# Start-up reordering of an attention and mixture-of-experts layer: query-weight centring moved first, value projection, store and reload split by batch

A Trainium2 kernel in raw Bass, reviewed for correctness before it was run.

## The reference

~~~python
import numpy as np
import jax
import jax.numpy as jnp
def _softmax(x, axis=-1):
    return jax.nn.softmax(x, axis=axis)
def _gelu(x):
    return jax.nn.gelu(x, approximate=True)
def _silu(x):
    return jax.nn.silu(x)
def _sigmoid(x):
    return jax.nn.sigmoid(x)
def _layernorm(x, axis=-1, eps=1e-05):
    m = jnp.mean(x, axis=axis, keepdims=True)
    v = jnp.var(x, axis=axis, keepdims=True)
    return (x - m) / jnp.sqrt(v + eps)
def _scatter_add(tgt, idx, src, axis=0):
    return tgt.at[idx].add(src)
def _segment_sum(src, seg, n):
    return jax.ops.segment_sum(src, seg, n)
kernel_name = 'mk_xattn_ffn_d1_seqx_r4_cc687d'
def setup_inputs(seed: int=0):
    np.random.seed(seed)
    _w = jnp.asarray
    def _rec_inputs():
        import jax
        import jax.numpy as jnp
        _rk = jax.random.key(seed)
        x = -0.0002928 + 1 * jax.random.normal(jax.random.fold_in(_rk, 1), (2, 1024, 256), jnp.float32)
        _lenS = 1024 - jax.random.randint(jax.random.fold_in(_rk, 7), (2,), 0, max(1, 1024 // 4) + 1, jnp.int32)
        _lenS2 = 77 - jax.random.randint(jax.random.fold_in(_rk, 8), (2,), 0, max(1, 77 // 4) + 1, jnp.int32)
        _ctx_1024P = jax.random.normal(jax.random.fold_in(_rk, 11), (2, 16, 256), jnp.float32)
        _ctx_1024c = jax.random.dirichlet(jax.random.fold_in(_rk, 511), 0.3 * jnp.ones((16,), jnp.float32), (2, 77))
        _ctx_1024t = jnp.einsum('bsk,bkd->bsd', _ctx_1024c, _ctx_1024P)
        _ctx_1024t = _ctx_1024t * jax.lax.rsqrt(jnp.mean(jnp.square(_ctx_1024t)) + 1e-12) * 0.953939
        ctx_1024 = 2.81802e-05 + 1.00001 * (_ctx_1024t + 0.3 * jax.random.normal(jax.random.fold_in(_rk, 611), (2, 77, 256), jnp.float32))
        return (x, ctx_1024)
    x, ctx_1024 = _rec_inputs()
    def _L0_xattn_setup():
        import jax, jax.numpy as jnp
        import numpy as np
        D_MODEL = 256
        N_HEADS = 16
        HEAD_DIM = D_MODEL // N_HEADS
        key = jax.random.key(seed)
        k1, k2, k3, k4, k5, k6 = jax.random.split(key, 6)
        B, T_q, T_kv = (4, 256, 1024)
        s = 1.0 / np.sqrt(D_MODEL)
        return {'query': jax.random.normal(k1, (B, T_q, D_MODEL), dtype=jnp.float32), 'kv_source': jax.random.normal(k2, (B, T_kv, D_MODEL), dtype=jnp.float32), 'w_q': jax.random.normal(k3, (D_MODEL, D_MODEL), dtype=jnp.float32) * s, 'w_k': jax.random.normal(k4, (D_MODEL, D_MODEL), dtype=jnp.float32) * s, 'w_v': jax.random.normal(k5, (D_MODEL, D_MODEL), dtype=jnp.float32) * s, 'w_o': jax.random.normal(k6, (D_MODEL, D_MODEL), dtype=jnp.float32) * s}
    _L0_xattn_all = _L0_xattn_setup()
    _L0_xattn_in = {k: v for k, v in _L0_xattn_all.items() if k in ('w_q', 'w_k', 'w_v', 'w_o')}
    del _L0_xattn_all
    def _L0_ffn_setup():
        import jax, jax.numpy as jnp
        import numpy as np
        NUM_EXPERTS = 8
        TOP_K = 2
        ROUTE_SCALE = 1.0
        DIM = 256
        HID = 256
        B, S = (2, 1024)
        key = jax.random.key(seed)
        ks = jax.random.split(key, 9)
        sc = 0.05
        return {'x': jax.random.normal(ks[0], (B, S, DIM), dtype=jnp.float32), 'gate_w': jax.random.normal(ks[1], (NUM_EXPERTS, DIM), dtype=jnp.float32) * sc, 'w1': jax.random.normal(ks[2], (NUM_EXPERTS, HID, DIM), dtype=jnp.float32) * sc, 'w2': jax.random.normal(ks[3], (NUM_EXPERTS, DIM, HID), dtype=jnp.float32) * sc, 'w3': jax.random.normal(ks[4], (NUM_EXPERTS, HID, DIM), dtype=jnp.float32) * sc, 'sw1': jax.random.normal(ks[5], (HID, DIM), dtype=jnp.float32) * sc, 'sw2': jax.random.normal(ks[6], (DIM, HID), dtype=jnp.float32) * sc, 'sw3': jax.random.normal(ks[7], (HID, DIM), dtype=jnp.float32) * sc, 'expert_bias': jnp.zeros((NUM_EXPERTS,), dtype=jnp.float32)}
    _L0_ffn_all = _L0_ffn_setup()
    _L0_ffn_in = {k: v for k, v in _L0_ffn_all.items() if k in ('gate_w', 'w1', 'w2', 'w3', 'sw1', 'sw2', 'sw3', 'expert_bias')}
    del _L0_ffn_all
    return {'x': x, 'ctx_1024': ctx_1024, 'L0_xattn_w_q': _L0_xattn_in['w_q'], 'L0_xattn_w_k': _L0_xattn_in['w_k'], 'L0_xattn_w_v': _L0_xattn_in['w_v'], 'L0_xattn_w_o': _L0_xattn_in['w_o'], 'L0_ffn_gate_w': _L0_ffn_in['gate_w'], 'L0_ffn_w1': _L0_ffn_in['w1'], 'L0_ffn_w2': _L0_ffn_in['w2'], 'L0_ffn_w3': _L0_ffn_in['w3'], 'L0_ffn_sw1': _L0_ffn_in['sw1'], 'L0_ffn_sw2': _L0_ffn_in['sw2'], 'L0_ffn_sw3': _L0_ffn_in['sw3'], 'L0_ffn_expert_bias': _L0_ffn_in['expert_bias']}
def reference(x, ctx_1024, L0_xattn_w_q, L0_xattn_w_k, L0_xattn_w_v, L0_xattn_w_o, L0_ffn_gate_w, L0_ffn_w1, L0_ffn_w2, L0_ffn_w3, L0_ffn_sw1, L0_ffn_sw2, L0_ffn_sw3, L0_ffn_expert_bias):
    import jax
    import jax.numpy as jnp
    def _L0_xattn_ref(query, kv_source, w_q, w_k, w_v, w_o):
        import jax, jax.numpy as jnp
        import numpy as np
        D_MODEL = 256
        N_HEADS = 16
        HEAD_DIM = D_MODEL // N_HEADS
        B, T_q, _ = query.shape
        T_kv = kv_source.shape[1]
        q = (query @ w_q.T).reshape(B, T_q, N_HEADS, HEAD_DIM)
        k = (kv_source @ w_k.T).reshape(B, T_kv, N_HEADS, HEAD_DIM)
        v = (kv_source @ w_v.T).reshape(B, T_kv, N_HEADS, HEAD_DIM)
        scale = HEAD_DIM ** (-0.5)
        attn = jax.nn.softmax(jnp.einsum('bqhd,bkhd->bhqk', q, k) * scale, axis=-1)
        out = jnp.einsum('bhqk,bkhd->bqhd', attn, v).reshape(B, T_q, D_MODEL)
        return out @ w_o.T
    def _L0_ffn_ref(x, gate_w, w1, w2, w3, sw1, sw2, sw3, expert_bias):
        import jax, jax.numpy as jnp
        import numpy as np
        NUM_EXPERTS = 8
        TOP_K = 2
        ROUTE_SCALE = 1.0
        DIM = 256
        HID = 256
        B, S = (2, 1024)
        bs, slen, dim = x.shape
        xf = x.reshape(-1, dim)
        scores = jax.nn.sigmoid((xf @ gate_w.T).astype(jnp.float32))
        _, sel = jax.lax.top_k(scores + expert_bias[None, :], TOP_K)
        top_scores = jnp.take_along_axis(scores, sel, axis=1) * ROUTE_SCALE
        flat_sel = sel.reshape(-1)
        order = jnp.argsort(flat_sel, stable=True)
        scores_sorted = top_scores.reshape(-1)[order]
        tok_idx = order // TOP_K
        expert_ids = flat_sel[order]
        routed = xf[tok_idx]
        routed = (routed.astype(jnp.float32) * scores_sorted[:, None]).astype(x.dtype)
        out_r = jnp.zeros_like(routed)
        for e in range(NUM_EXPERTS):
            m = (expert_ids == e)[:, None]
            h = jax.nn.silu(routed @ w1[e].T) * (routed @ w3[e].T)
            out_r = out_r + jnp.where(m, h @ w2[e].T, jnp.zeros((), routed.dtype))
        shared = jax.nn.silu(xf @ sw1.T) * (xf @ sw3.T) @ sw2.T
        out_r = (out_r.astype(jnp.float32) * scores_sorted[:, None]).astype(x.dtype)
        out = shared.at[tok_idx].add(out_r)
        return out.reshape(bs, slen, dim)
    x = x + _L0_xattn_ref(_layernorm(x, axis=-1), ctx_1024, L0_xattn_w_q, L0_xattn_w_k, L0_xattn_w_v, L0_xattn_w_o)
    x = x + _L0_ffn_ref(_layernorm(x, axis=-1), L0_ffn_gate_w, L0_ffn_w1, L0_ffn_w2, L0_ffn_w3, L0_ffn_sw1, L0_ffn_sw2, L0_ffn_sw3, L0_ffn_expert_bias)
    return x
_drawn_inputs = setup_inputs
def setup_inputs(seed=0):
    import zlib
    import numpy as np
    out = dict(_drawn_inputs(seed))
    spreads = {'L0_ffn_expert_bias': (0.0, 0.1)}
    factors = {}
    for name, (base, spread) in spreads.items():
        noise = np.random.default_rng([zlib.crc32(name.encode()), seed]).standard_normal(out[name].shape)
        drawn = base * np.exp(spread * noise) if base else spread * noise
        out[name] = jnp.asarray(drawn.astype(out[name].dtype))
    for name, factor in factors.items():
        out[name] = (out[name] * factor).astype(out[name].dtype)
    return out
~~~

## The kernel before

This version passed the check below.

Parts that the change does not touch are left out, as marked.

~~~python
import numpy as np
import concourse.bass as bass
from concourse import mybir
F32 = mybir.dt.float32
F32R = mybir.dt.float32r
BF16 = mybir.dt.bfloat16
I32 = mybir.dt.int32
U32 = mybir.dt.uint32
ALU = mybir.AluOpType
ACT = mybir.ActivationFunctionType
AXX = mybir.AxisListType.X
P = 128
BATCH, SEQ, DIM = 2, 1024, 256
KEYS, HEADS = 77, 16
HD = DIM // HEADS
TOKENS = BATCH * SEQ
TILES = TOKENS // P
TILES_PER_BATCH = SEQ // P
KT = DIM // P
EXPERTS, TOPK = 8, 2
EPS = 1e-5
BANK = 512
HEADS_PER_BANK = 4
BANK_COLS = HEADS_PER_BANK * KEYS
HALF_COLS = HEADS * KEYS // 2
CHUNKS = -(-HEADS * KEYS // P)
WHOLE_CHUNKS, CHUNK_REST = divmod(HEADS * KEYS, P)
PCOLS = CHUNKS * P
VHEADS = 3
VN = CHUNKS * VHEADS
VW = VHEADS * HD
HV = HD + 1
VALUE_SPLIT = 8
SPLIT_FROM, SPLIT_PARTS = 2, (3, 3, 3, 3, 3, 3, 3, 2, 2, 2)
SCATTERS = {10: (0,), 11: (1,), 12: (2, 3), 14: (4, 5), 15: (6, 7)}
SHARED_SPLIT = {12: (0, 1), 14: (2, 3)}
SPLIT_BESIDE = {2: 6, 3: 7, 4: 8, 13: 9, 17: 10, 21: 11, 25: 12, 48: 13, 49: 14, 50: 15}
HOME = (2, 3, 0, 1, 4, 5, 2, 3, 4, 5, 2, 3, 4, 5, 2, 3)
UP = 2 * DIM
EW = KT * UP + KT * DIM
REGION = TOKENS + P
EXPERT, SCORE, ID_EVEN, ID_ODD = DIM, DIM + 2, DIM + 4, DIM + 5
ROW = DIM + 6
ROW_BUFS = 8
LIST_BUFS = 4
RESULTS = TOPK * TOKENS
TILES_B = TOPK * TOKENS // P + EXPERTS - 1
PART = 512
PARTS = (EXPERTS + 1) * EW // PART
PART_ORDER = tuple(range(EXPERTS * EW // PART, PARTS)) + tuple(range(EXPERTS * EW // PART))
SHARED_PARTS = EW // PART
STAGES = 4
PIECE = 256
GROUPS = ((0, 4), (4, 4), (8, 2), (10, 2), (12, 2), (14, 2))
PROJECTED = (8, 12, 14, 15, 16, 16)
EARLY = 9
ITEMS = TILES + TILES_B
LAST_EXPERT = EARLY + TILES_B - 1
POOL_SUMS = 4
SUM_GROUPS = ((0, 2), (2, 2), (4, 2), (6, 2), (8, 1), (9, 2), (11, 2), (13, 2), (15, 1))
LOGIT_COL, COUNT_COL = DIM, DIM + 32
RANK_COL, PEAK_COL = DIM, DIM
TABLE_LINKS = 13
WARM_UP = 7
TURNED_BANK = (0, 2, 3)
# ... lines 66 to 72 left out
CHOICE, MASKS, PLACES = 4, 5, 6
# ... lines 74 to 97 left out
def layer_kernel(nc, x, xt, ctxt, wqt, wkt, wvt, wot, gatet, bias, wffn, out):
    def sb(name, n, dt=F32):
        return nc.alloc_sbuf_tensor(name, [P, n], dt)
    lists = nc.dram_tensor("lists", [EXPERTS * REGION + P, ROW], F32, kind="Internal").ap()
    results = nc.dram_tensor("results", [RESULTS + 2 * P, DIM], F32, kind="Internal").ap()
    resid = sb("resid", TILES * DIM)
    value_rows = nc.dram_tensor("value_rows", [BATCH, HEADS * KEYS, HD], F32, kind="Internal").ap()
# ... lines 105 to 178 left out
    psum = nc.alloc_psum_tensor("psum", [P, 8 * BANK], F32)
    bank = [psum[:, n * BANK:(n + 1) * BANK] for n in range(8)]
    o_b, q_b, a_b, r_b = bank[4:8]
    hidden_b, ht_b, y_b = (bank[1], bank[0]), bank[3], bank[2]
    score_view = (psum[:, 0:4 * BANK].rearrange("p (g c) -> p g c", g=4)[:, :, 0:BANK_COLS]
                  .rearrange("p g (h k) -> p g h k", k=KEYS))
    s = {name: nc.alloc_semaphore(name) for name in (
        "x0_in x1_in x2_in x3_in xt0_in xt1_in xt2_in xt3_in ctx_in wk_in wq_in wv_in wo_in gate_in bias_in "
        "w_in0 w_in1 w_in2 w_in3 split_hi split_lo "
        "filled masked pads_done k_ps k_high k_low k_masked head_rows v_ps v_out v_stored v_in0 v_in1 v_done "
        "mean_ps centred "
        "ln1_step rstd1_done q_ps q_high q_low s_ps maxed peak_ps peak_out shifted exped pt_ps pt_out "
        "pv_ps inv_done normed at_ps at_out o_ps x1_done ln2_step rstd2_done xn2_done "
# ... lines 192 to 197 left out
    b_in, b_out = [s[f"b_in{n}"] for n in range(LIST_BUFS)], [s["b_out0"], s["b_out1"]]
    c_in = [s[f"c_in{n}"] for n in range(len(SUM_GROUPS))]
    links_of = [2 + 2 * n + 6 for _, n in GROUPS]
    links_before = [sum(links_of[:g]) for g in range(len(GROUPS))]
    with nc.Block() as block:
        @block.sync
        def _(sp):
            x_tiles = x.rearrange("(t p) d -> p t d", p=P)
            resid_tiles = resid[:, :].rearrange("p (t d) -> p t d", d=DIM)
            xt_tiles, turned = xt.rearrange("p (t d) -> p t d", d=DIM), v3(x_t[:, :], TILES)
            sp.dma_start(wk, wkt).then_inc(s["wk_in"], 16)
            sp.dma_start(turned[:, 0:1, :], xt_tiles[:, 0:1, :]).then_inc(s["xt0_in"], 16)
            sp.dma_start(resid_tiles[:, 0:1, :], x_tiles[:, 0:1, :]).then_inc(s["x0_in"], 16)
            sp.dma_start(turned[:, 1:3, :], xt_tiles[:, 1:3, :]).then_inc(s["xt1_in"], 16)
            sp.dma_start(resid_tiles[:, 1:3, :], x_tiles[:, 1:3, :]).then_inc(s["x1_in"], 16)
            sp.wait_ge(s["v_stored"], 16)
            sp.wait_ge(s["filled"], 17)
            for b in range(BATCH):
                to = v3(v_rows[b], CHUNKS)
                sp.dma_start(to[:, 0:WHOLE_CHUNKS, :], value_rows[b, 0:WHOLE_CHUNKS * P, :]
                             .rearrange("(c p) d -> p c d", p=P)).then_inc(s[f"v_in{b}"], 16)
                sp.dma_start(to[0:CHUNK_REST, WHOLE_CHUNKS, :],
                             value_rows[b, WHOLE_CHUNKS * P:, :]).then_inc(s[f"v_in{b}"], 16)
            sp.dma_start(turned[:, 3:9, :], xt_tiles[:, 3:9, :]).then_inc(s["xt2_in"], 16)
            sp.dma_start(wo[:, :], wot).then_inc(s["wo_in"], 16)
            sp.dma_start(resid_tiles[:, 3:9, :], x_tiles[:, 3:9, :]).then_inc(s["x2_in"], 16)
            for n, part in enumerate(PART_ORDER):
                if n == STAGES:
                    sp.dma_start(turned[:, 9:, :], xt_tiles[:, 9:, :]).then_inc(s["xt3_in"], 16)
                    sp.dma_start(resid_tiles[:, 9:, :], x_tiles[:, 9:, :]).then_inc(s["x3_in"], 16)
                need(sp, s["split_lo"], (n - STAGES + 1) * (PART // PIECE))
                sp.dma_start(w_stage[:, cols(n % STAGES, PART)],
                             wffn[:, cols(part, PART)]).then_inc(w_in[n % STAGES], 16)
            sp.wait_ge(s["pads_done"], 4)
            sp.dma_start(lists[EXPERTS * REGION:, :], pad_rows[:, :]).then_inc(s["pad_out"], 16)
            sp.wait_ge(s["counted"], 1)
            for e in range(EXPERTS):
                n_rows = sp.value_load(counts_i[0:1, e:e + 1])
                sp.dma_start(lists[bass.ds(n_rows + e * REGION, P), :], pad_rows[:, :]).then_inc(s["pad_out"], 16)
            sp.wait_ge(s["table_step"], TABLE_LINKS)
            sp.wait_ge(s["pad_out"], 16 * (EXPERTS + 1))
            for n in range(ROW_BUFS):
# ... lines 240 to 258 left out
        def _(pool):
            fills = ((ident, 0.0), (head_of, 1.0), (mean_of, 1.0 / DIM), (val_mask, 1.0), (upper, 1.0), (ones, 1.0),
                     (silu_table, 0.0), (ones_e, 1.0), (minus_half, -0.5), (row_max, 0.0), (v_rows0, 0.0), (act_s, 0.0))
            for t, value in fills:
                pool.memset(t[:, :], value).then_inc(s["filled"], 1)
            pool.memset(probs[:, HEADS * KEYS:PCOLS], 0.0).then_inc(s["filled"], 1)
            for t, pitch, n in ((iota_e, 1, EXPERTS), (iota_m, P, TILES), (iota_j, 1, TILES_B)):
                pool.iota(t[:, :], pattern=[[pitch, n]], base=0, channel_multiplier=0,
                          allow_small_or_imprecise_dtypes=True).then_inc(s["filled"], 1)
            pool.iota(ids[:, :], pattern=[[P * TOPK, TILES]], base=0, channel_multiplier=TOPK,
                      allow_small_or_imprecise_dtypes=True).then_inc(s["filled"], 1)
            pool.wait_ge(s["filled"], 17)
            def cut(t, op, fill, base, pattern, per_partition):
                pool.affine_select(out=t, in_=t, compare_op=op, fill=fill, base=base, pattern=[pattern],
# ... lines 273 to 313 left out
            def low_part(n):
                pool.wait_ge(s["split_hi"], n + 1)
                for piece in range(PART // PIECE):
                    to = bass.ds(PART_ORDER[n] * PART + piece * PIECE, PIECE)
                    of = bass.ds((n % STAGES) * PART + piece * PIECE, PIECE)
                    pool.tensor_tensor(w_lo[:, to], w_stage[:, of], w_hi[:, to].bitcast(F32),
                                       ALU.subtract).then_inc(s["split_lo"], 1)
            query_scale(0)
            for i in range(TILES):
# ... lines 323 to 343 left out
            for j in range(TILES_B):
                par = j % 2
                pool.wait_ge(s["b_y"], j + 1)
                pool.indirect_dma_start(
                    results, bass.IndirectOffsetOnAxis(ap=place[:, j:j + 1], axis=0),
                    y_rows[:, cols(par)], None).then_inc(b_out[par], 16)
            for g in range(POOL_SUMS):
                t, tiles = SUM_GROUPS[g]
                rows_b = sum_tiles[:, t:t + tiles, :]
                pool.wait_ge(c_in[g], 16)
                for u in range(tiles):
                    pool.tensor_tensor(x2_t[:, cols(t + u)], rows_b[:, u, 0:DIM], rows_b[:, u, DIM:],
                                       ALU.add).then_inc(s["c_pool"], 1)
        @block.scalar
        def _(act):
            act.dma_start(ctx_t, ctxt).then_inc(s["ctx_in"], 16)
            act.dma_start(wq[:, :], wqt).then_inc(s["wq_in"], 16)
            act.dma_start(wv, wvt).then_inc(s["wv_in"], 16)
            act.dma_start(gate[:, :], gatet).then_inc(s["gate_in"], 16)
            act.dma_start(bias_b[:, :], bias.partition_broadcast(P)).then_inc(s["bias_in"], 16)
            def copied(to, source, ready, value, done):
                act.wait_ge(s[ready], value)
                act.activation(to, source, ACT.Copy).then_inc(s[done], 1)
            act.wait_ge(s["k_ps"], 1)
            act.activation(k_raw_hi, r_b[:, 0:2 * BATCH * KEYS], ACT.Copy,
                           scale=float(HD) ** -0.5).then_inc(s["k_high"], 1)
            def peaks(i):
                copied(peak_t[:, :], q_b[:, PEAK_COL:PEAK_COL + P], "peak_ps", i + 1, "peak_out")
            def exponentials(i, g):
                if g == 0:
                    act.wait_ge(s["shifted"], i + 1)
                    act.wait_ge(s["rstd1_done"], i + 1)
# ... lines 376 to 378 left out
            def probs_out(i, g):
                n = min(BANK, PCOLS - BANK * g)
                copied(probs_t[:, BANK * g:BANK * g + n], bank[TURNED_BANK[g]][:, 0:n], "pt_ps", 3 * i + g + 1, "pt_out")
            def high_parts(parts):
                for n in parts:
# ... lines 384 to 386 left out
            def tokens_t(t):
                copied(x2_t[:, cols(t)], r_b[:, 0:DIM], "t2_ps", t + 1, "t2_out")
            def logits(t):
                g = group_ending(t)
                if g is not None:
                    act.wait_ge(s["gate_ps"], t + 1)
                    n = GROUPS[g][1] * EXPERTS
                    act.activation(th[:, 0:n], r_b[:, LOGIT_COL:LOGIT_COL + n], ACT.Tanh,
                                   scale=0.5).then_inc(s["tanh_g"], 1)
            def normed_rows(t):
# ... lines 397 to 422 left out
            def step_b(n):
                copied(h_hi[:, :], ht_b[:, 0:DIM], "b_ht_ps", n + 1, "b_h_high")
                if n + 3 < ITEMS and shared_tile(n + 3) is None:
                    x_high(n + 3 - EARLY)
                if n + 2 < ITEMS:
                    silu(n + 2)
                beside = split_beside(n)
                if beside is not None:
                    shared_high(beside)
                if shared_tile(n) is None:
                    j = n - EARLY
                    act.wait_ge(s["b_y_ps"], n + 1)
                    need(act, b_out[j % 2], (j - j % 2) * 8)
                    act.activation(y_rows[:, cols(j % 2)], y_b[:, 0:DIM], ACT.Copy,
                                   scale=share[:, j:j + 1]).then_inc(s["b_y"], 1)
            copied(q_hi[:, :], q_b[:, 0:DIM], "q_ps", 1, "q_high")
            copied(v_raw, o_b[0:KEYS, 0:BATCH * DIM], "v_ps", 1, "v_out")
            act.wait_ge(s["v_out"], 1)
            act.dma_start(value_rows.rearrange("b (h k) d -> k b h d", k=KEYS),
                          v_raw.rearrange("k (b h d) -> k b h d", b=BATCH, d=HD)).then_inc(s["v_stored"], 16)
            for i in range(TILES):
                if live(i - 3):
                    normed_rows(i - 3)
                if live(i - 4):
                    tokens_t(i - 4)
                high_parts(parts_at(i)[:2])
                for t in SHARED_SPLIT.get(i, ()):
                    shared_high(t)
                peaks(i)
                high_parts(parts_at(i)[2:])
                exponentials(i, 0)
                exponentials(i, 1)
                if live(i + 1):
                    copied(q_hi[:, :], q_b[:, 0:DIM], "q_ps", i + 2, "q_high")
                if live(i - 4):
                    logits(i - 4)
                if live(i - 1):
                    copied(attn_t[:, :], a_b[:, 0:DIM], "at_ps", i, "at_out")
                probs_out(i, 0)
                probs_out(i, 1)
                probs_out(i, 2)
            tokens_t(TILES - 4)
            normed_rows(TILES - 3)
            act.activation(silu_table[:, :], silu_table[:, :], ACT.Silu)
            shared_high(4)
            shared_high(5)
            tokens_t(TILES - 3)
            silu(0)
            normed_rows(TILES - 2)
            copied(attn_t[:, :], a_b[:, 0:DIM], "at_ps", TILES, "at_out")
            logits(TILES - 3)
            tokens_t(TILES - 2)
            silu(1)
            copied(h_hi[:, :], ht_b[:, 0:DIM], "b_ht_ps", 1, "b_h_high")
            normed_rows(TILES - 1)
            silu(2)
            tokens_t(TILES - 1)
            logits(TILES - 1)
            copied(h_hi[:, :], ht_b[:, 0:DIM], "b_ht_ps", 2, "b_h_high")
            silu(3)
            for n in range(2, ITEMS):
                step_b(n)
        @block.vector
        def _(dve):
            tt, stt, ts = dve.tensor_tensor, dve.scalar_tensor_tensor, dve.tensor_scalar
            def values(b):
                dve.wait_ge(s[f"v_in{b}"], 32)
                to = v3(vals[:, cols(b, VN * HV)], VN)
                source = v3(v_rows[b], CHUNKS)
                for h in range(VHEADS):
                    tt(to[:, h::VHEADS, 0:HD], source, val_mask[:, h::VHEADS].unsqueeze(2)
                       .to_broadcast([P, CHUNKS, HD]), ALU.mult).then_inc(s["v_done"], 1)
                dve.tensor_copy(to[:, :, HD:HV], val_mask[:, :].unsqueeze(2)).then_inc(s["v_done"], 1)
            def keys(b):
                for half in range(2):
# ... lines 498 to 514 left out
            def residual(t):
                x1 = resid[:, cols(t)]
                dve.wait_ge(s["o_ps"], t + 1)
                tt(x1, x1, a_b[:, 0:DIM], ALU.add).then_inc(s["x1_done"], 1)
                dve.wait_ge(s["x1_done"], t + 1)
                dve.bn_stats(stats2[:, :], x1).then_inc(s["ln2_step"], 1)
# ... lines 521 to 527 left out
            def divided(t):
                heads = v3(o_b[:, 0:HEADS * HV], HEADS)
                dve.wait_ge(s["pv_ps"], t + 1)
                dve.reciprocal(row_inv[:, :].unsqueeze(2), heads[:, :, HD:HV]).then_inc(s["inv_done"], 1)
                dve.wait_ge(s["inv_done"], t + 1)
                tt(v3(attn[:, :], HEADS), heads[:, :, 0:HD],
                   row_inv[:, :].unsqueeze(2).to_broadcast([P, HEADS, HD]), ALU.mult).then_inc(s["normed"], 1)
            def query_low(t):
                dve.wait_ge(s["q_high"], t + 1)
                tt(q_lo[:, :], q_b[:, 0:DIM], q_hi[:, :].bitcast(F32), ALU.subtract).then_inc(s["q_low"], 1)
            def route_choice(g):
                n, done, w = GROUPS[g][1], links_before[g], GROUPS[g][1] * EXPERTS
# ... lines 540 to 545 left out
                tt(v3(ranked[:, 0:w], n), v3(score[:, 0:w], n),
                   bias_b[:, :].unsqueeze(1).to_broadcast([P, n, EXPERTS]), ALU.add).then_inc(step, 1)
                dve.wait_ge(step, done + 2)
                for u in range(n):
# ... lines 550 to 582 left out
            def ranks_picked(g):
                first, n = GROUPS[g]
                w = n * EXPERTS
                hot = onehot[:, 0:2 * w].rearrange("p (t k e) -> p t k e", t=n, k=TOPK)
                to = picked_r[:, 0:2 * w].rearrange("p (t k e) -> p t k e", t=n, k=TOPK)
                dve.wait_ge(s["rank_ps"], g + 1)
                tt(to, hot, v3(a_b[:, RANK_COL:RANK_COL + w], n).unsqueeze(2)
                   .to_broadcast([P, n, TOPK, EXPERTS]), ALU.mult).then_inc(s["rank_read"], 1)
            def placed(g):
                first, n = GROUPS[g]
                slot, w = first % ROW_BUFS, n * EXPERTS
                meta = rows[:, slot * ROW:(slot + n) * ROW].rearrange("p (t c) -> p t c", t=n)
                to = picked_r[:, 0:2 * w].rearrange("p (t k e) -> p t k e", t=n, k=TOPK)
                dve.tensor_copy(meta[:, :, EXPERT:EXPERT + TOPK], v3(chosen[:, 0:n * TOPK], n)).then_inc(s["place_step"], 1)
                dve.wait_ge(s["rank_read"], g + 1)
                dve.tensor_reduce(v3(ranks2[:, 0:n * TOPK], n), to, axis=AXX, op=ALU.add).then_inc(s["place_step"], 1)
                dve.tensor_copy(meta[:, :, ID_EVEN:ID_ODD + 1],
                                ids[:, first:first + n].unsqueeze(2).to_broadcast([P, n, 2])).then_inc(s["place_step"], 1)
                dve.wait_ge(s["place_step"], 4 * g + 3)
                stt(dest_f[:, 0:n * TOPK], chosen[:, 0:n * TOPK], float(REGION), ranks2[:, 0:n * TOPK],
                    ALU.mult, ALU.add).then_inc(s["place_step"], 1)
                dve.wait_ge(s["place_step"], 4 * g + 4)
                dve.tensor_copy(dest[:, first * TOPK:(first + n) * TOPK],
                                dest_f[:, 0:n * TOPK]).then_inc(s["dest_done"], 1)
            def shared_low(t):
                dve.wait_ge(s["x2_high"], t + 1)
                tt(shared_lo[t], x2_t[:, cols(t)], shared_hi[t].bitcast(F32),
                   ALU.subtract).then_inc(s["x2_low"], 1)
            dve.wait_ge(s["masked"], 1)
            dve.tensor_reduce(head_row[:, :], ident[:, :].rearrange("p (g j) -> p j g", g=4)[:, 0:HEADS_PER_BANK, :],
                              axis=AXX, op=ALU.add).then_inc(s["head_rows"], 1)
            dve.wait_ge(s["head_rows"], 1)
            ts(v3(of_head[:, :], HEADS_PER_BANK), head_row[:, :].unsqueeze(2)
               .to_broadcast([P, HEADS_PER_BANK, KEYS]), -1.0, None, ALU.mult).then_inc(s["head_rows"], 1)
            dve.wait_ge(s["k_high"], 1)
            stt(k_raw_lo, r_b[:, 0:2 * BATCH * KEYS], float(HD) ** -0.5, k_raw_hi.bitcast(F32),
                ALU.mult, ALU.subtract).then_inc(s["k_low"], 1)
            dve.wait_ge(s["mean_ps"], 1)
            tt(v3(wq_c[:, :], KT), v3(wq[:, :], KT), a_b[:, 0:DIM].unsqueeze(1).to_broadcast([P, KT, DIM]),
               ALU.subtract).then_inc(s["centred"], 1)
            dve.wait_ge(s["masked"], 4)
            dve.wait_ge(s["k_low"], 1)
            keys(0)
            query_low(0)
            stats_first(0)
            stats_mean(0)
            stats_variance(0)
            for i in range(TILES):
                dve.wait_ge(s["s_ps"], i + 1)
                if i == 0:
                    dve.wait_ge(s["filled"], 17)
                dve.tensor_reduce(v3(row_max[:, :], 4)[:, :, 0:HEADS_PER_BANK], score_view,
                                  axis=AXX, op=ALU.max).then_inc(s["maxed"], 1)
                if live(i - 2):
                    residual(i - 2)
# ... lines 638 to 653 left out
                if i == 0:
                    dve.wait_ge(s["masked"], 4 + 2 * CHUNKS)
                    values(0)
                if i == 1:
                    keys(1)
                    values(1)
                if placing is not None:
                    placed(placing)
# ... lines 662 to 666 left out
            def x_low(j):
                par = j % 2
                dve.wait_ge(s["b_x_high"], j + 1)
                tt(x2_lo[:, cols(par)], q_b[:, 0:DIM], x2_hi[:, cols(par)].bitcast(F32),
                   ALU.subtract).then_inc(s["b_x_low"], 1)
            def hidden(n):
                par = n % 2
# ... lines 674 to 676 left out
                if shared_tile(n) is not None:
                    tt(to, act_s[:, :], up, ALU.mult).then_inc(s["b_hid"], 1)
                else:
                    j = n - EARLY
                    stt(to, up, share[:, j:j + 1], act_s[:, :], ALU.mult, ALU.mult).then_inc(s["b_hid"], 1)
            def h_low(n):
                dve.wait_ge(s["b_h_high"], n + 1)
                tt(h_lo[:, :], ht_b[:, 0:DIM], h_hi[:, :].bitcast(F32), ALU.subtract).then_inc(s["b_h_low"], 1)
            def shared_added(n):
                dve.wait_ge(s["b_y_ps"], n + 1)
                acc = resid[:, cols(shared_tile(n))]
                tt(acc, acc, y_b[:, 0:DIM], ALU.add).then_inc(s["b_added"], 1)
            def mine(j):
                buf = j % LIST_BUFS
# ... lines 691 to 694 left out
            def my_share(j):
# ... lines 696 to 699 left out
                a += (ID_EVEN, ID_ODD)[j % 2]
                tt(place[:, j:j + 1], list_rows[:, a:a + 1], is_mine[:, 1:2], ALU.add).then_inc(s["b_share"], 1)
                dve.wait_ge(s["b_share"], 2 * (j + 1))
                tt(share[:, j:j + 1], shares[:, 0:1], shares[:, 1:2], ALU.add).then_inc(s["b_meta"], 1)
            def step_b(n):
                h_low(n)
# ... lines 706 to 745 left out
            dve.wait_ge(s["counts_ps"], 1)
            dve.tensor_copy(counts_i[:, :], r_b[:, COUNT_COL:COUNT_COL + EXPERTS]).then_inc(s["counted"], 1)
            dve.tensor_copy(counts[:, :], r_b[:, COUNT_COL:COUNT_COL + EXPERTS]).then_inc(table, 1)
            ranks_picked(last)
            placed(last)
# ... lines 751 to 754 left out
            tt(v3(over[:, :], EXPERTS), counts[:, :].unsqueeze(2).to_broadcast([P, EXPERTS, TILES]),
               iota_m[:, :].unsqueeze(1).to_broadcast([P, EXPERTS, TILES]), ALU.is_gt).then_inc(table, 1)
            step_b(3)
            dve.wait_ge(table, 2)
# ... lines 759 to 763 left out
            tt(v3(passed, TILES_B), iota_j[:, :].unsqueeze(2).to_broadcast([P, TILES_B, EXPERTS]),
               end_tile[:, :].unsqueeze(1).to_broadcast([P, TILES_B, EXPERTS]), ALU.is_ge).then_inc(table, 1)
            step_b(4)
            dve.wait_ge(table, 5)
            dve.tensor_reduce(expert_f[:, :], v3(passed, TILES_B), axis=AXX, op=ALU.add).then_inc(table, 1)
            tt(v3(passed_n, TILES_B), v3(passed, TILES_B),
               n_tiles[:, :].unsqueeze(1).to_broadcast([P, TILES_B, EXPERTS]), ALU.mult).then_inc(table, 1)
            dve.wait_ge(table, 7)
            dve.tensor_reduce(before_f[:, :], v3(passed_n, TILES_B), axis=AXX, op=ALU.add).then_inc(table, 1)
            dve.wait_ge(table, 8)
            tt(row_f[:, :], iota_j[:, :], before_f[:, :], ALU.subtract).then_inc(table, 1)
            dve.wait_ge(table, 9)
            ts(before_f[:, :], expert_f[:, :], float(REGION), None, ALU.mult).then_inc(table, 1)
# ... lines 777 to 781 left out
            def summed(g):
                t, tiles = SUM_GROUPS[g]
                acc, rows_b = v3(resid[:, :], TILES)[:, t:t + tiles, :], sum_tiles[:, t:t + tiles, :]
                if g < POOL_SUMS:
                    dve.wait_ge(s["c_pool"], t + tiles)
                    dve.wait_ge(s["b_added"], t + tiles)
                    tt(acc, acc, v3(x2_t[:, :], TILES)[:, t:t + tiles, :], ALU.add).then_inc(s["c_sum"], 1)
                    return
                dve.wait_ge(c_in[g], 16)
                dve.wait_ge(s["b_added"], t + tiles)
                tt(acc, acc, rows_b[:, :, 0:DIM], ALU.add).then_inc(s["c_first"], 1)
                dve.wait_ge(s["c_first"], g - POOL_SUMS + 1)
                tt(acc, acc, rows_b[:, :, DIM:], ALU.add).then_inc(s["c_sum"], 1)
            for n in range(5, ITEMS):
                step_b(n)
                if n >= ITEMS - 2:
                    summed(n - (ITEMS - 2))
            for g in range(2, len(SUM_GROUPS)):
                summed(g)
        @block.tensor
        def _(pe):
            mm = pe.matmul
            def product(to, stationary, moving, start=True, stop=True, group=True):
                (ah, al), (bh, bl) = stationary, moving
                mm(to, ah, bl, start=start, stop=False, skip_group_check=not group)
                mm(to, al, bh, start=False, stop=False, skip_group_check=not group)
                return mm(to, ah, bh, start=False, stop=stop and group, skip_group_check=not group)
            def transposed(to, source):
                for kt in range(KT):
                    last = pe.transpose(to[:, cols(kt, P)], source[:, cols(kt, P)], ident[:, :])
                return last
            def values():
                pe.wait_ge(s["wv_in"], 16)
                for b in range(BATCH):
                    for kt in range(KT):
                        last = mm(o_b[0:KEYS, cols(b)], ctx_t[:, cols(kt * BATCH + b, KEYS)], wv[:, cols(kt)],
                                  start=kt == 0, stop=kt == KT - 1)
                last.then_inc(s["v_ps"], 1)
            def queries(t):
                first_of = {0: "xt0_in", 1: "xt1_in", 3: "xt2_in", 9: "xt3_in"}
                if t in first_of:
                    pe.wait_ge(s[first_of[t]], 16)
                need(pe, s["q_low"], t)
                for half in range(2):
                    for kt in range(KT):
                        last = mm(q_b[:, cols(half, P)], wq_c[:, kt * DIM + half * P:kt * DIM + (half + 1) * P],
                                  x_t[:, t * DIM + kt * P:t * DIM + (kt + 1) * P], start=kt == 0, stop=kt == KT - 1)
                last.then_inc(s["q_ps"], 1)
            def scores(t):
                batch = t // TILES_PER_BATCH
                pe.wait_ge(s["q_low"], t + 1)
                if t % TILES_PER_BATCH == 0:
# ... lines 834 to 845 left out
            def shifted(t):
# ... lines 847 to 849 left out
                for g in range(4):
                    tile = slice(32 * g, 32 * (g + 1))
                    last = mm(bank[g][:, 0:BANK_COLS], peak_t[tile, :], of_head[tile, :], start=False, stop=True,
                              skip_group_check=True)
                last.then_inc(s["shifted"], 1)
# ... lines 855 to 871 left out
            def attn_transposed(t):
                pe.wait_ge(s["normed"], t + 1)
                need(pe, s["x1_done"], t)
                transposed(a_b, attn).then_inc(s["at_ps"], 1)
            def projected(t):
                if t == 0:
                    pe.wait_ge(s["wo_in"], 16)
                pe.wait_ge(s["at_out"], t + 1)
                for kt in range(KT):
                    last = mm(a_b[:, 0:DIM], attn_t[:, cols(kt, P)], wo[:, cols(kt)],
                              start=kt == 0, stop=kt == KT - 1)
                last.then_inc(s["o_ps"], 1)
            def normed_transposed(t):
# ... lines 885 to 888 left out
                slot = t % ROW_BUFS
                transposed(r_b, rows[:, slot * ROW:slot * ROW + DIM]).then_inc(s["t2_ps"], 1)
            def gates(t):
                if t == 0:
                    pe.wait_ge(s["gate_in"], 16)
                pe.wait_ge(s["t2_out"], t + 1)
                a = LOGIT_COL + (t - GROUPS[group_of(t)][0]) * EXPERTS
                for kt in range(KT):
                    last = mm(r_b[:, a:a + EXPERTS], x2_t[:, t * DIM + kt * P:t * DIM + (kt + 1) * P],
                              gate[:, cols(kt, EXPERTS)], start=kt == 0, stop=kt == KT - 1)
                last.then_inc(s["gate_ps"], 1)
            def ranks(g):
# ... lines 901 to 903 left out
                pe.wait_ge(s["route_step"], links_before[g] + links_of[g])
                mm(a_b[:, RANK_COL:RANK_COL + w], upper[:, :], mask[:, first * EXPERTS:first * EXPERTS + w],
                   start=True, stop=False)
                if g:
                    mm(v3(a_b[:, RANK_COL:RANK_COL + w], n), ones[:, :],
                       mask_sum[:, cols(g, EXPERTS)].unsqueeze(1).to_broadcast([P, n, EXPERTS]),
                       start=False, stop=False)
                for u in range(n - 1):
                    left = n - 1 - u
                    last = mm(v3(a_b[:, RANK_COL + (u + 1) * EXPERTS:RANK_COL + w], left), ones[:, :],
                              mask[:, cols(first + u, EXPERTS)].unsqueeze(1).to_broadcast([P, left, EXPERTS]),
                              start=False, stop=u == n - 2)
                last.then_inc(s["rank_ps"], 1)
            def counted():
                mm(r_b[:, COUNT_COL:COUNT_COL + EXPERTS], ones[:, :],
                   mask_sum[:, cols(len(GROUPS), EXPERTS)]).then_inc(s["counts_ps"], 1)
            pe.wait_ge(s["filled"], 3)
            for _ in range(WARM_UP):
                mm(bank[0][:, 0:P], mean_of[:, :], mean_of[:, :])
            pe.wait_ge(s["ctx_in"], 16)
            pe.wait_ge(s["wk_in"], 16)
            for half in range(2):
                for kt in range(KT):
                    last = mm(r_b[:, cols(half, BATCH * KEYS)],
                              wk[:, kt * DIM + half * P:kt * DIM + (half + 1) * P],
                              ctx_t[:, cols(kt, BATCH * KEYS)], start=kt == 0, stop=kt == KT - 1)
            last.then_inc(s["k_ps"], 1)
            pe.wait_ge(s["wq_in"], 16)
            for kt in range(KT):
                last = mm(a_b[:, 0:DIM], mean_of[:, :], wq[:, cols(kt)], start=kt == 0, stop=kt == KT - 1)
            last.then_inc(s["mean_ps"], 1)
            pe.wait_ge(s["centred"], 1)
            queries(0)
            values()
            for i in range(TILES):
                scores(i)
                if live(i - 1):
                    attended(i - 1, 0, VALUE_SPLIT)
                if i == 0:
                    pe.wait_ge(s["masked"], 1)
                    pe.wait_ge(s["filled"], 17)
                peaks(i)
                if live(i - 1):
                    attended(i - 1, VALUE_SPLIT, CHUNKS)
                shifted(i)
                g = group_ending(i - PLACES)
                if g is not None:
                    ranks(g)
                if live(i + 1):
                    queries(i + 1)
                if live(i - 4):
                    gates(i - 4)
                pe.wait_ge(s["exped"], 2 * i + 1)
                probs_transposed(i, 0, 4)
                if live(i - 1):
                    attn_transposed(i - 1)
                pe.wait_ge(s["exped"], 2 * i + 2)
                probs_transposed(i, 4, CHUNKS)
                if live(i - 3):
                    normed_transposed(i - 3)
                if live(i - 1):
                    projected(i - 1)
            def rows_transposed(j):
                need(pe, s["b_x_low"], j)
                pe.wait_ge(b_in[j % LIST_BUFS], 16 * (j // LIST_BUFS + 1))
                transposed(q_b, list_rows[:, cols(j % LIST_BUFS, ROW)]).then_inc(s["b_t_ps"], 1)
# ... lines 970 to 974 left out
            def gate_up(n, column):
# ... lines 976 to 979 left out
                else:
                    pe.wait_ge(s["x2_low"], t + 1)
                    x = shared_hi[t], shared_lo[t]
                for kt in range(KT):
                    last = product(hidden_b[n % 2], [v[:, cols(kt, P)] for v in x],
                                   [v[:, bass.ds(column + kt * UP, UP)] for v in (w_hi, w_lo)],
                                   start=kt == 0, stop=kt == KT - 1)
                last.then_inc(s["b_h_ps"], 1)
            ahead = [EXPERTS * EW]
# ... lines 989 to 991 left out
            def down(n, column):
                pe.wait_ge(s["b_h_low"], n + 1)
                for kt in range(KT):
                    last = product(y_b[:, 0:DIM], [v[:, cols(kt, P)] for v in (h_hi, h_lo)],
                                   [v[:, bass.ds(column + KT * UP + kt * DIM, DIM)] for v in (w_hi, w_lo)],
# ... lines 997 to 1041 left out
_OUT = ((BATCH, SEQ, DIM), "float32")
# ... lines 1043 to 1045 left out
def kernel(**inputs):
# ... lines 1047 to 1070 left out
    args = [nc.dram_tensor(n, v.shape, mybir.dt.from_np(v.dtype), kind="ExternalInput").ap()
            for n, v in arrays.items()]
    out = nc.dram_tensor("out_x", (TOKENS, DIM), mybir.dt.from_np(np.dtype(_OUT[1])), kind="ExternalOutput").ap()
# ... lines 1074 to 1077 left out
~~~

## The change

The change shortens the start of the layer. The query weights are loaded and centred before the key projection, so the first queries can begin sooner. The value projection, its round trip through `value_rows` and the reload are done per batch: batch 0 before the token loop through `o_b`, batch 1 inside trip 0 through the idle bank `r_b`. Batch 1's values are first needed half-way through the tiles, so its transfers need not delay tile 0.

~~~diff
--- before.py
+++ after.py
@@ -209,19 +209,21 @@
             sp.dma_start(turned[:, 0:1, :], xt_tiles[:, 0:1, :]).then_inc(s["xt0_in"], 16)
             sp.dma_start(resid_tiles[:, 0:1, :], x_tiles[:, 0:1, :]).then_inc(s["x0_in"], 16)
             sp.dma_start(turned[:, 1:3, :], xt_tiles[:, 1:3, :]).then_inc(s["xt1_in"], 16)
             sp.dma_start(resid_tiles[:, 1:3, :], x_tiles[:, 1:3, :]).then_inc(s["x1_in"], 16)
-            sp.wait_ge(s["v_stored"], 16)
-            sp.wait_ge(s["filled"], 17)
-            for b in range(BATCH):
+            def value_rows_in(b):
+                sp.wait_ge(s["v_stored"], 16 * (b + 1))
                 to = v3(v_rows[b], CHUNKS)
                 sp.dma_start(to[:, 0:WHOLE_CHUNKS, :], value_rows[b, 0:WHOLE_CHUNKS * P, :]
                              .rearrange("(c p) d -> p c d", p=P)).then_inc(s[f"v_in{b}"], 16)
                 sp.dma_start(to[0:CHUNK_REST, WHOLE_CHUNKS, :],
                              value_rows[b, WHOLE_CHUNKS * P:, :]).then_inc(s[f"v_in{b}"], 16)
+            sp.wait_ge(s["filled"], 17)
+            value_rows_in(0)
             sp.dma_start(turned[:, 3:9, :], xt_tiles[:, 3:9, :]).then_inc(s["xt2_in"], 16)
             sp.dma_start(wo[:, :], wot).then_inc(s["wo_in"], 16)
             sp.dma_start(resid_tiles[:, 3:9, :], x_tiles[:, 3:9, :]).then_inc(s["x2_in"], 16)
+            value_rows_in(1)
             for n, part in enumerate(PART_ORDER):
                 if n == STAGES:
                     sp.dma_start(turned[:, 9:, :], xt_tiles[:, 9:, :]).then_inc(s["xt3_in"], 16)
                     sp.dma_start(resid_tiles[:, 9:, :], x_tiles[:, 9:, :]).then_inc(s["x3_in"], 16)
@@ -355,10 +357,10 @@
                     pool.tensor_tensor(x2_t[:, cols(t + u)], rows_b[:, u, 0:DIM], rows_b[:, u, DIM:],
                                        ALU.add).then_inc(s["c_pool"], 1)
         @block.scalar
         def _(act):
+            act.dma_start(wq[:, :], wqt).then_inc(s["wq_in"], 16)
             act.dma_start(ctx_t, ctxt).then_inc(s["ctx_in"], 16)
-            act.dma_start(wq[:, :], wqt).then_inc(s["wq_in"], 16)
             act.dma_start(wv, wvt).then_inc(s["wv_in"], 16)
             act.dma_start(gate[:, :], gatet).then_inc(s["gate_in"], 16)
             act.dma_start(bias_b[:, :], bias.partition_broadcast(P)).then_inc(s["bias_in"], 16)
             def copied(to, source, ready, value, done):
@@ -435,12 +437,14 @@
                     need(act, b_out[j % 2], (j - j % 2) * 8)
                     act.activation(y_rows[:, cols(j % 2)], y_b[:, 0:DIM], ACT.Copy,
                                    scale=share[:, j:j + 1]).then_inc(s["b_y"], 1)
             copied(q_hi[:, :], q_b[:, 0:DIM], "q_ps", 1, "q_high")
-            copied(v_raw, o_b[0:KEYS, 0:BATCH * DIM], "v_ps", 1, "v_out")
-            act.wait_ge(s["v_out"], 1)
-            act.dma_start(value_rows.rearrange("b (h k) d -> k b h d", k=KEYS),
-                          v_raw.rearrange("k (b h d) -> k b h d", b=BATCH, d=HD)).then_inc(s["v_stored"], 16)
+            def values_stored(b, source):
+                copied(v_raw[:, cols(b)], source[0:KEYS, 0:DIM], "v_ps", b + 1, "v_out")
+                act.wait_ge(s["v_out"], b + 1)
+                act.dma_start(value_rows[b].rearrange("(h k) d -> k h d", k=KEYS),
+                              v_raw[:, cols(b)].rearrange("k (h d) -> k h d", d=HD)).then_inc(s["v_stored"], 16)
+            values_stored(0, o_b)
             for i in range(TILES):
                 if live(i - 3):
                     normed_rows(i - 3)
                 if live(i - 4):
@@ -453,8 +457,10 @@
                 exponentials(i, 0)
                 exponentials(i, 1)
                 if live(i + 1):
                     copied(q_hi[:, :], q_b[:, 0:DIM], "q_ps", i + 2, "q_high")
+                if i == 0:
+                    values_stored(1, r_b)
                 if live(i - 4):
                     logits(i - 4)
                 if live(i - 1):
                     copied(attn_t[:, :], a_b[:, 0:DIM], "at_ps", i, "at_out")
@@ -613,14 +619,14 @@
                               axis=AXX, op=ALU.add).then_inc(s["head_rows"], 1)
             dve.wait_ge(s["head_rows"], 1)
             ts(v3(of_head[:, :], HEADS_PER_BANK), head_row[:, :].unsqueeze(2)
                .to_broadcast([P, HEADS_PER_BANK, KEYS]), -1.0, None, ALU.mult).then_inc(s["head_rows"], 1)
+            dve.wait_ge(s["mean_ps"], 1)
+            tt(v3(wq_c[:, :], KT), v3(wq[:, :], KT), a_b[:, 0:DIM].unsqueeze(1).to_broadcast([P, KT, DIM]),
+               ALU.subtract).then_inc(s["centred"], 1)
             dve.wait_ge(s["k_high"], 1)
             stt(k_raw_lo, r_b[:, 0:2 * BATCH * KEYS], float(HD) ** -0.5, k_raw_hi.bitcast(F32),
                 ALU.mult, ALU.subtract).then_inc(s["k_low"], 1)
-            dve.wait_ge(s["mean_ps"], 1)
-            tt(v3(wq_c[:, :], KT), v3(wq[:, :], KT), a_b[:, 0:DIM].unsqueeze(1).to_broadcast([P, KT, DIM]),
-               ALU.subtract).then_inc(s["centred"], 1)
             dve.wait_ge(s["masked"], 4)
             dve.wait_ge(s["k_low"], 1)
             keys(0)
             query_low(0)
@@ -809,14 +815,14 @@
             def transposed(to, source):
                 for kt in range(KT):
                     last = pe.transpose(to[:, cols(kt, P)], source[:, cols(kt, P)], ident[:, :])
                 return last
-            def values():
-                pe.wait_ge(s["wv_in"], 16)
-                for b in range(BATCH):
-                    for kt in range(KT):
-                        last = mm(o_b[0:KEYS, cols(b)], ctx_t[:, cols(kt * BATCH + b, KEYS)], wv[:, cols(kt)],
-                                  start=kt == 0, stop=kt == KT - 1)
+            def values(b, to):
+                if b == 0:
+                    pe.wait_ge(s["wv_in"], 16)
+                for kt in range(KT):
+                    last = mm(to[0:KEYS, 0:DIM], ctx_t[:, cols(kt * BATCH + b, KEYS)], wv[:, cols(kt)],
+                              start=kt == 0, stop=kt == KT - 1)
                 last.then_inc(s["v_ps"], 1)
             def queries(t):
                 first_of = {0: "xt0_in", 1: "xt1_in", 3: "xt2_in", 9: "xt3_in"}
                 if t in first_of:
@@ -919,23 +925,23 @@
                    mask_sum[:, cols(len(GROUPS), EXPERTS)]).then_inc(s["counts_ps"], 1)
             pe.wait_ge(s["filled"], 3)
             for _ in range(WARM_UP):
                 mm(bank[0][:, 0:P], mean_of[:, :], mean_of[:, :])
+            pe.wait_ge(s["wq_in"], 16)
+            for kt in range(KT):
+                last = mm(a_b[:, 0:DIM], mean_of[:, :], wq[:, cols(kt)], start=kt == 0, stop=kt == KT - 1)
+            last.then_inc(s["mean_ps"], 1)
             pe.wait_ge(s["ctx_in"], 16)
             pe.wait_ge(s["wk_in"], 16)
             for half in range(2):
                 for kt in range(KT):
                     last = mm(r_b[:, cols(half, BATCH * KEYS)],
                               wk[:, kt * DIM + half * P:kt * DIM + (half + 1) * P],
                               ctx_t[:, cols(kt, BATCH * KEYS)], start=kt == 0, stop=kt == KT - 1)
             last.then_inc(s["k_ps"], 1)
-            pe.wait_ge(s["wq_in"], 16)
-            for kt in range(KT):
-                last = mm(a_b[:, 0:DIM], mean_of[:, :], wq[:, cols(kt)], start=kt == 0, stop=kt == KT - 1)
-            last.then_inc(s["mean_ps"], 1)
             pe.wait_ge(s["centred"], 1)
             queries(0)
-            values()
+            values(0, o_b)
             for i in range(TILES):
                 scores(i)
                 if live(i - 1):
                     attended(i - 1, 0, VALUE_SPLIT)
@@ -950,8 +956,10 @@
                 if g is not None:
                     ranks(g)
                 if live(i + 1):
                     queries(i + 1)
+                if i == 0:
+                    values(1, r_b)
                 if live(i - 4):
                     gates(i - 4)
                 pe.wait_ge(s["exped"], 2 * i + 1)
                 probs_transposed(i, 0, 4)
~~~

## The check

The check is the build for the chip, then a run in the instruction-level simulator with its race detector on. The run must end, and the outputs must be finite and agree with the reference within bounds. The ways it can end:

A. it passes
B. a data race: two accesses to the same memory (SBUF, PSUM or DRAM) that nothing orders, a PSUM bank conflict among them
C. a semaphore race: a wait that different increments can meet, or an increment or clear that is not ordered with a wait and can change what the wait sees
D. deadlock or hang: instructions wait on each other for ever, whether the build finds the cycle, the simulator stops, or the run times out
E. NaN or inf turns up in an output or on the way
F. wrong values: finite, but they differ from the reference by more than the check allows
G. a read of memory that was never written or still holds another tile's data, or an access out of bounds
H. the build refuses the kernel: no space, an operand or instruction that the hardware rules do not allow, or a check of the builder such as low-precision accumulation
I. the chip stops the program with an error

## The review, before the run

**Bank `r_b`.** The key projection fills it. ACT reads it for `k_high` and DVE reads it for `k_low`. `values(1, r_b)` overwrites it in trip 0, after `scores(0)` has waited on `q_low` >= 1. DVE issues `query_low(0)` only after `dve.wait_ge(s["k_low"], 1)`, so both reads are finished. ACT then reads the bank after `v_ps` >= 2 and waits `v_out` >= 2. The next visible writer is `normed_transposed(0)` in trip 3. By then PE has waited on `exped` of trip 1, which ACT issues after that `v_out` wait. This is safe.

**Bank `o_b`.** ACT's copy of batch 0 leads through `v_out`, the store, `v_in0` and DVE `values(0)`. `attended(0)` in trip 1 should sit behind that chain, as it did before. Its own waits are in lines left out.

**Bank `a_b`.** The mean product still ends before `centred`, and PE waits for `centred` before `queries(0)`. DVE reads `a_b` while PE writes `r_b`, which are different banks.

**Order and hangs.** PE now runs mean, keys, then waits for `centred`. DVE runs `centred`, then `k_low`. ACT's `k_high` needs only `k_ps`. In trip 0, ACT waits `q_ps` >= 2, then `v_ps` >= 2. PE issues both without needing anything later from ACT. SP blocks on `v_stored` >= 32 only after issuing `xt0`–`xt2`, `x0`–`x2` and `wo`. Nothing in trip 0 needs the weight parts behind that wait. No cycle was found.

**Shapes.** `v_raw[:, cols(b)]` is 77 x 256, split as 16 heads of 16. `value_rows[b]` is 1232 x 16. The source `[0:KEYS, 0:DIM]` matches. The DRAM halves are disjoint. Arithmetic is unchanged.

**Longer lifetimes.** `ctx_t`, `wv` and `v_raw` appear to be views whose definitions are not shown, and they now live to the end of trip 0. The weight staging loop stays behind `v_stored` >= 32, which protects any sharing with the staging or split weights. The loads of `turned[:, 3:9]`, `wo` and `resid_tiles[:, 3:9]` now follow only the first store. Sharing there would be a data race, but nothing shown suggests it.

**Semaphore `v_stored`.** This deserves the least trust. Before, one store raised it by 16 and SP waited for 16. Now two separate DMAs each add 16:
- SP waits `sp.wait_ge(s["v_stored"], 16 * (b + 1))`, that is 16 and then 32.
- The wait for 16 must mean that batch 0's store has landed.
- ACT issues the second store after `v_ps` >= 2, with no wait on `v_stored`.

The second store could still be safe if something placed it after SP's first wait:
- Its predecessors are `peaks(0)`, `shifted(0)`, `exponentials(0, …)`, `queries(1)` and `values(1)`. Those need `q_low`, `maxed`, `peak_out`, `rstd1_done` and `xt1_in`.
- The only consumer of SP's first reload is DVE `values(0)`, which waits on `v_in0`. It comes after the `maxed` reduction in trip 0, and nothing shown on the path to `v_ps` = 2 waits for it.

So both stores may be in flight together, and increments of the second can help meet the wait for 16. SP would then read `value_rows[0]` before it is complete. Sharing ACT's queue does not help. The Trainium skill's "DMA: Bandwidth & Descriptors" says completion is not FIFO per issuing engine and asks for one semaphore per in-flight slot.

Other parts of the kernel keep that rule: `x0_in`–`x3_in`, `xt0_in`–`xt3_in`, `w_in0`–`w_in3` and a `c_in` for each sum group. `v_in{b}` takes two DMAs, but its only wait is for the full 32.

In simulated time the first store probably lands well before the second is issued, so the numbers would come out right. A detector that goes by order rather than time should still object. The way to a pass is a detector that treats one queue's DMAs as ordered.

A 29%, B 7%, C 57%, D 2%, E 1%, F 1%, G 1%, H 1%, I 1%.

Forecast: C.

## The result

The version failed with a semaphore race.

~~~text
SemaphoreRace: Activation (I-1386) increments semaphore 131:v_stored from 16 to 32 and is not ordered after SP (I-59)'s wait for it >= 16, which can be met by Activation (I-1374) (incremented it to 16) and also by this update: on hardware the wait may pass after either.
~~~

## The repair

A later version passed the same check. Against the failing version:

~~~diff
--- before.py
+++ after.py
@@ -179,19 +179,19 @@
     psum = nc.alloc_psum_tensor("psum", [P, 8 * BANK], F32)
     bank = [psum[:, n * BANK:(n + 1) * BANK] for n in range(8)]
     o_b, q_b, a_b, r_b = bank[4:8]
     hidden_b, ht_b, y_b = (bank[1], bank[0]), bank[3], bank[2]
     score_view = (psum[:, 0:4 * BANK].rearrange("p (g c) -> p g c", g=4)[:, :, 0:BANK_COLS]
                   .rearrange("p g (h k) -> p g h k", k=KEYS))
     s = {name: nc.alloc_semaphore(name) for name in (
         "x0_in x1_in x2_in x3_in xt0_in xt1_in xt2_in xt3_in ctx_in wk_in wq_in wv_in wo_in gate_in bias_in "
         "w_in0 w_in1 w_in2 w_in3 split_hi split_lo "
-        "filled masked pads_done k_ps k_high k_low k_masked head_rows v_ps v_out v_stored v_in0 v_in1 v_done "
+        "filled masked pads_done k_ps k_high k_low k_masked head_rows v_ps v_out v_stored0 v_stored1 v_in0 v_in1 v_done "
         "mean_ps centred "
         "ln1_step rstd1_done q_ps q_high q_low s_ps maxed peak_ps peak_out shifted exped pt_ps pt_out "
         "pv_ps inv_done normed at_ps at_out o_ps x1_done ln2_step rstd2_done xn2_done "
         "t2_ps t2_out gate_ps tanh_g route_step rank_ps rank_read place_step dest_done "
         "scat0 scat1 scat2 scat3 scat4 scat5 scat6 scat7 counts_ps counted table_step pad_out "
         "x2_high x2_low b_in0 b_in1 b_in2 b_in3 b_t_ps b_x_high b_x_low b_h_ps b_silu b_hid b_ht_ps b_h_high b_h_low b_y_ps "
         "b_added b_y b_mine b_share b_meta b_out0 b_out1 "
         "c_in0 c_in1 c_in2 c_in3 c_in4 c_in5 c_in6 c_in7 c_in8 c_pool c_first c_sum c_out").split()}
     w_in, scat = [s[f"w_in{n}"] for n in range(STAGES)], [s[f"scat{n}"] for n in range(ROW_BUFS)]
@@ -205,19 +205,19 @@
             x_tiles = x.rearrange("(t p) d -> p t d", p=P)
             resid_tiles = resid[:, :].rearrange("p (t d) -> p t d", d=DIM)
             xt_tiles, turned = xt.rearrange("p (t d) -> p t d", d=DIM), v3(x_t[:, :], TILES)
             sp.dma_start(wk, wkt).then_inc(s["wk_in"], 16)
             sp.dma_start(turned[:, 0:1, :], xt_tiles[:, 0:1, :]).then_inc(s["xt0_in"], 16)
             sp.dma_start(resid_tiles[:, 0:1, :], x_tiles[:, 0:1, :]).then_inc(s["x0_in"], 16)
             sp.dma_start(turned[:, 1:3, :], xt_tiles[:, 1:3, :]).then_inc(s["xt1_in"], 16)
             sp.dma_start(resid_tiles[:, 1:3, :], x_tiles[:, 1:3, :]).then_inc(s["x1_in"], 16)
             def value_rows_in(b):
-                sp.wait_ge(s["v_stored"], 16 * (b + 1))
+                sp.wait_ge(s[f"v_stored{b}"], 16)
                 to = v3(v_rows[b], CHUNKS)
                 sp.dma_start(to[:, 0:WHOLE_CHUNKS, :], value_rows[b, 0:WHOLE_CHUNKS * P, :]
                              .rearrange("(c p) d -> p c d", p=P)).then_inc(s[f"v_in{b}"], 16)
                 sp.dma_start(to[0:CHUNK_REST, WHOLE_CHUNKS, :],
                              value_rows[b, WHOLE_CHUNKS * P:, :]).then_inc(s[f"v_in{b}"], 16)
             sp.wait_ge(s["filled"], 17)
             value_rows_in(0)
             sp.dma_start(turned[:, 3:9, :], xt_tiles[:, 3:9, :]).then_inc(s["xt2_in"], 16)
             sp.dma_start(wo[:, :], wot).then_inc(s["wo_in"], 16)
@@ -436,19 +436,19 @@
                     act.wait_ge(s["b_y_ps"], n + 1)
                     need(act, b_out[j % 2], (j - j % 2) * 8)
                     act.activation(y_rows[:, cols(j % 2)], y_b[:, 0:DIM], ACT.Copy,
                                    scale=share[:, j:j + 1]).then_inc(s["b_y"], 1)
             copied(q_hi[:, :], q_b[:, 0:DIM], "q_ps", 1, "q_high")
             def values_stored(b, source):
                 copied(v_raw[:, cols(b)], source[0:KEYS, 0:DIM], "v_ps", b + 1, "v_out")
                 act.wait_ge(s["v_out"], b + 1)
                 act.dma_start(value_rows[b].rearrange("(h k) d -> k h d", k=KEYS),
-                              v_raw[:, cols(b)].rearrange("k (h d) -> k h d", d=HD)).then_inc(s["v_stored"], 16)
+                              v_raw[:, cols(b)].rearrange("k (h d) -> k h d", d=HD)).then_inc(s[f"v_stored{b}"], 16)
             values_stored(0, o_b)
             for i in range(TILES):
                 if live(i - 3):
                     normed_rows(i - 3)
                 if live(i - 4):
                     tokens_t(i - 4)
                 high_parts(parts_at(i)[:2])
                 for t in SHARED_SPLIT.get(i, ()):
                     shared_high(t)
~~~

## Why

**The fault.** The change turns one store of `value_rows` into two, one per batch, and lets both count on one semaphore. Each call of `values_stored(b, source)` ends in `.then_inc(s["v_stored"], 16)`. SP waits with `sp.wait_ge(s["v_stored"], 16 * (b + 1))`, so for 16 before it reloads batch 0 and for 32 before it reloads batch 1.

The wait for 16 is meant to say that batch 0's store has landed. It says only that 16 increments have arrived, from whichever store. That meaning needs the second store to add nothing before the first has landed. The checker found that the second store's increment is not ordered after SP's wait.

Nothing visible makes it wait:
- On ACT, `values_stored(0, o_b)` comes before the token loop. `values_stored(1, r_b)` comes in trip 0, after `peaks(0)`, both `exponentials` calls and the copy for `q_ps` 2. Its own waits are on `v_ps` >= 2 and `v_out` >= 2. `v_out` is raised by ACT's copy into `v_raw`, not by the store.
- On PE, `values(1, r_b)` follows `queries(1)`, whose `need(pe, s["q_low"], t)` asks for 1. DVE supplies that with `query_low(0)`, before its loop.
- SP's reload of batch 0 shows itself through `v_in0`. Its visible reader is DVE's `values(0)`, which stands in trip 0 after the `maxed` reduction. No visible step towards `v_ps` = 2 needs it.

The tool confirms this for the parts left out. The code shown has two updates of `v_stored`, both on ACT. The one that reaches 16, I-1374, is therefore batch 0's store. The one from 16 to 32, I-1386, is batch 1's. SP's I-59 is the wait for 16 inside `value_rows_in(0)`. I-1386 "is not ordered after" that wait, so either update can meet it. In this run the first store did bring the count to 16 before the second raised it. The checker objects to the missing order, not to a wrong number.

The version before had one store of both batches, one increment of 16 and one wait for 16. No second update existed.

**The repair.** Three lines act together:
- The name list allocates `v_stored0` and `v_stored1`.
- The store ends in `.then_inc(s[f"v_stored{b}"], 16)`.
- SP waits with `sp.wait_ge(s[f"v_stored{b}"], 16)`.

Each semaphore now has one store that raises it and one wait for its full 16. The wait before batch 0's reload can be met by batch 0's store and by nothing else. This is a cure, not a silencing: the wait now states the fact that the reload needs. Nothing else in the repair differs.

The rest of the change stands unaltered in the version that passed. The early mean product, the swapped loads of `wq` and `ctx_t`, the use of `r_b` for batch 1 and the late reload of batch 1 are therefore not the fault.

**Not settled.** The simulator stopped at this race, so nothing shown says what numbers the failing version would have given. Nor is it shown whether an ACT wait for `v_stored` >= 16 before the second store would satisfy the check (not run). That wait would let the first store land before the second starts. It would order the second increment after the first one, though not after SP's wait.

## On a chip

It could do harm, though probably rarely: the Trainium skill's "DMA: Bandwidth & Descriptors" says that the parts of a DMA count up separately and that two DMAs in flight on one semaphore can fill each other's count, so SP could reload rows of `value_rows[0]` that have not landed and batch 0 could get wrong values with no error. Batch 1's store is issued only after tile 0's exponentials, so the first store has probably landed by then; that is a reading of the code and was not run on a chip.

## The review in hindsight

The forecast was C and the review named the very wait the tool reported. The deciding step was to ask what keeps the second store behind SP's first wait. It listed the predecessors of `values_stored(1, r_b)` and followed SP's reload to its only visible reader, DVE's `values(0)`, finding that "nothing shown on the path to `v_ps` = 2 waits for it".

It also refused the two comforts that lay at hand. Both stores sit on ACT's queue, and it said that sharing the queue does not help. The first store very likely lands first, and it said that a detector going by order should still object. The message bears this out: the count did reach 16 by the first store, and the race was reported all the same.

The comparison with `v_in{b}`, where two DMAs share a semaphore but the only wait shown is for the full 32, drew the right line between a safe and an unsafe sharing. The places it closed as safe, such as the reuse of `r_b` and the new engine order, stayed as they were in the version that passed.

## What to carry to other kernels

When one DMA is split into several, look again at its completion semaphore. Where several DMAs share one, check whether each wait asks for the full sum of all the DMAs that can have added to it by then. For a wait that asks for less, check what keeps the later DMAs from being issued before that wait has passed or before the DMAs that it counts are known to have landed. Follow the waits from the partial wait, or from the landing of the DMAs that it counts, to the issue of the next DMA, and do not count on the same queue or on the time between them. If no such order is found, give each transfer in flight its own semaphore, as the repair does.
